# A change to a kernel

A Trainium2 kernel in raw Bass. Each change is traced through the code before it is run; then its result is given, and at the end why.

## The inputs

From the reference program:

~~~python
kernel_name = 'mk_adj_ffn_d1_adj_r2_6334aa'
_drawn_inputs = setup_inputs
def setup_inputs(seed: int=0):
    np.random.seed(seed)
    _w = jnp.asarray
    def _rec_inputs():
        import jax
        import jax.numpy as jnp
        _gk = jax.random.key(seed)
        x = -0.0002422 + 1 * jax.random.normal(jax.random.fold_in(_gk, 1), (32, 256, 512), jnp.float32)
        _w = (1.0 + jnp.arange(256, dtype=jnp.float32)) ** (-0.5)
        _w = _w / _w.mean()
        _pij = jnp.clip(0.03125 * _w[:, None] * _w[None, :], 0.0, 1.0)
        _a = jax.random.uniform(jax.random.fold_in(_gk, 2), (32, 256, 256)) < _pij
        adj = _a.astype(jnp.int32)
        return (x, adj)
    x, adj = _rec_inputs()
    def _L0_gnn_setup():
        import jax, jax.numpy as jnp
        import numpy as np
        IN_DIM = 512
        OUT_DIM = 512
        BATCH = 128
        NUM_OBJS = 100
        key = jax.random.key(seed)
        k1, k2, k3, k4, k5 = jax.random.split(key, 5)
        stdv = 1.0 / np.sqrt(OUT_DIM)
        feature = jax.random.normal(k1, (BATCH, NUM_OBJS, IN_DIM), dtype=jnp.float32)
        graph = jax.random.randint(k2, (BATCH, NUM_OBJS, NUM_OBJS), 0, 2, dtype=jnp.int32)
        weight = jax.random.uniform(k3, (IN_DIM, OUT_DIM), dtype=jnp.float32, minval=-stdv, maxval=stdv)
        wq = jax.random.uniform(k4, (IN_DIM, OUT_DIM), dtype=jnp.float32, minval=-stdv, maxval=stdv)
        wk = jax.random.uniform(k5, (IN_DIM, OUT_DIM), dtype=jnp.float32, minval=-stdv, maxval=stdv)
        return {'feature': feature, 'graph': graph, 'weight': weight, 'wq': wq, 'wk': wk}
    _L0_gnn_all = _L0_gnn_setup()
    _L0_gnn_in = {k: v for k, v in _L0_gnn_all.items() if k in ('weight', 'wq', 'wk')}
    del _L0_gnn_all
    def _L0_ffn_setup():
        import jax, jax.numpy as jnp
        import numpy as np
        CAPACITY_FACTOR = 0.5
        NUM_HEADS = 16
        key = jax.random.key(seed)
        ks = jax.random.split(key, 6)
        B, N, D = (4, 2048, 512)
        s = 1.0 / np.sqrt(D)
        return {'token_inputs': jax.random.normal(ks[0], (B, N, D), jnp.float32), 'Wg': jax.random.normal(ks[1], (D, 1), jnp.float32) * s, 'Wq': jax.random.normal(ks[2], (D, D), jnp.float32) * s, 'Wk': jax.random.normal(ks[3], (D, D), jnp.float32) * s, 'Wv': jax.random.normal(ks[4], (D, D), jnp.float32) * s, 'Wo': jax.random.normal(ks[5], (D, D), jnp.float32) * s}
    _L0_ffn_all = _L0_ffn_setup()
    _L0_ffn_in = {k: v for k, v in _L0_ffn_all.items() if k in ('Wg', 'Wq', 'Wk', 'Wv', 'Wo')}
    del _L0_ffn_all
    return {'x': x, 'adj': adj, 'L0_gnn_weight': _L0_gnn_in['weight'], 'L0_gnn_wq': _L0_gnn_in['wq'], 'L0_gnn_wk': _L0_gnn_in['wk'], 'L0_ffn_Wg': _L0_ffn_in['Wg'], 'L0_ffn_Wq': _L0_ffn_in['Wq'], 'L0_ffn_Wk': _L0_ffn_in['Wk'], 'L0_ffn_Wv': _L0_ffn_in['Wv'], 'L0_ffn_Wo': _L0_ffn_in['Wo']}
def setup_inputs(seed=0):
    import zlib
    import numpy as np
    out = dict(_drawn_inputs(seed))
    spreads = {}
    factors = {}
    for name, (base, spread) in spreads.items():
        noise = np.random.default_rng([zlib.crc32(name.encode()), seed]).standard_normal(out[name].shape)
        drawn = base * np.exp(spread * noise) if base else spread * noise
        out[name] = jnp.asarray(drawn.astype(out[name].dtype))
    for name, factor in factors.items():
        out[name] = (out[name] * factor).astype(out[name].dtype)
    return out
~~~

## The kernel

This version passes the check below. Parts that the changes do not touch are left out, as marked.

~~~python
import math
from contextlib import ExitStack
import concourse.bass as bass
from concourse import mybir
def gnn_then_routed_attention(nc, x, adj_t, gnn_w, gnn_wq_t, gnn_wk_t, gate_w, wq, wk, wv, wo, out):
    fp32, fp16, i32 = mybir.dt.float32, mybir.dt.float16, mybir.dt.int32
    ALU, ACT, AX = mybir.AluOpType, mybir.ActivationFunctionType, mybir.AxisListType
    BATCHES, TOKENS, DIM = x.shape
    P = 128
    TC = TOKENS // P
    KC = DIM // P
    PICKED = TOKENS // 2
    HEADS = 16
    DH = DIM // HEADS
    GROUPS = P // DH
    EPS = 1e-5
    TINY = 2.0 ** -126
    FOLD = 2.0 ** -15
    assert PICKED == P and TC == 2 and KC == 4 and GROUPS == KC
    ctx = ExitStack()
    with ctx:
        def sb(name, shape, dt=fp32):
            return ctx.enter_context(nc.sbuf_tensor(name, shape, dt))
        def sem(name):
            return ctx.enter_context(nc.semaphore(name))
        def pair(name, shape):
            return [sb(f"{name}_hi", shape, fp16), sb(f"{name}_lo", shape, fp16)]
        NW = 7
        W_SLOTS = 5
# ... lines 30 to 42 left out
        unscale_scores = unscale[:, 4:5]
# ... lines 44 to 68 left out
        al_rec = sb("al_rec", [P, TC])
        alpha = pair("alpha", [P, TC, TOKENS])
        y = pair("y", [P, TC, DIM])
        xn2 = sb("xn2", [P, TC, DIM])
        xn2_s = pair("xn2_s", [P, TC, DIM])
        z_junk = sb("z_junk", [P, TC, DIM])
        z = sb("z", [P, TC])
        z_exp = sb("z_exp", [P, TC])
        z_den = sb("z_den", [P, TC])
        gate = sb("gate", [P, TC])
        gate_out = [sb(f"gate_out{i}", [P, TC]) for i in range(2)]
        cmp_junk = sb("cmp_junk", [P, TC, TOKENS], fp16)
        rank = sb("rank", [P, TC])
        pick = sb("pick", [P, TC, PICKED], fp16)
        pick_t = sb("pick_t", [P, TOKENS], fp16)
        sel_t = pair("sel_t", [P, KC, PICKED])
        q_t = pair("q_t", [P, KC, PICKED])
        k_t = pair("k_t", [P, KC, PICKED])
        v = pair("v", [P, HEADS, DH + 1])
        s_max = sb("s_max", [P, HEADS])
        s_bias = sb("s_bias", [P, HEADS])
        e = sb("e", [P, GROUPS, KC, PICKED])
        e_t = pair("e_t", [P, GROUPS, KC, PICKED])
        o_rec = sb("o_rec", [P, HEADS])
        o_norm = sb("o_norm", [P, HEADS, DH])
        o_t = pair("o_t", [P, KC, PICKED])
        proj = pair("proj", [P, DIM])
        banks = [ctx.enter_context(nc.psum_tensor(f"bank{i}", [P, DIM], fp32)) for i in range(8)]
        S, B = banks[:4], banks[4:]
        ps_xqk = [S[0], S[1]]
        ps_ot = S[2]
        ps_z = S[2]
        ps_pick_t = S[2][:, 0:TOKENS // 2].bitcast(fp16)
        ps_proj = S[3]
        ps_alpha = S[3]
        ps_scores = S
        ps_et = S
        ps_out = [B[0], B[1]]
        ps_sel = [B[2], B[3]]
        ps_q, ps_k, ps_v = B[2], B[3], B[0]
        ps_y = [B[1], B[2]]
        ps_xt = [B[0], B[1]]
        ps_msg = [B[1], B[2]]
        ps_o = [B[3], B[0]]
        ps_bound = [B[2], B[2], S[2], B[2]]
        consts_zeroed = sem("consts_zeroed")
# ... lines 115 to 149 left out
        xqk_psum = sem("xqk_psum")
# ... lines 151 to 181 left out
        k_psum = sem("k_psum")
        k_hi_ready = sem("k_hi_ready")
        k_lo_ready = sem("k_lo_ready")
        v_psum = sem("v_psum")
        v_hi_ready = sem("v_hi_ready")
        v_lo_ready = sem("v_lo_ready")
        scores_psum = sem("scores_psum")
        s_max_ready = sem("s_max_ready")
        s_bias_ready = sem("s_bias_ready")
        e_ready = sem("e_ready")
        et_psum = sem("et_psum")
        et_hi_ready = sem("et_hi_ready")
        et_lo_ready = sem("et_lo_ready")
        o_psum = sem("o_psum")
        o_rec_ready = sem("o_rec_ready")
        o_norm_ready = sem("o_norm_ready")
        ot_psum = sem("ot_psum")
        ot_hi_ready = sem("ot_hi_ready")
        ot_lo_ready = sem("ot_lo_ready")
        proj_psum = sem("proj_psum")
        proj_hi_ready = sem("proj_hi_ready")
        proj_lo_ready = sem("proj_lo_ready")
        out_psum = sem("out_psum")
        out_ready = sem("out_ready")
        gate_row_loaded = sem("gate_row_loaded")
        w_loaded = [sem(f"w{i}_loaded") for i in range(NW)]
        x_loaded = [sem(f"x_loaded{i}") for i in range(2)]
        adj_loaded = [sem(f"adj_loaded{i}") for i in range(2)]
        out_stored = [sem(f"out_stored{i}") for i in range(2)]
        WGROUPS = [(0, 2), (2, 3), (3, 6), (6, NW)]
        x_view = x.rearrange("b (c p) d -> b p c d", p=P)
        adj_view = adj_t.rearrange("b (c p) n -> b p c n", p=P)
        out_view = out.rearrange("b (c p) d -> b p c d", p=P)
        def periods(engine, period):
            period(0, 0, 0, gnn=True, attn=False, tail=False, nxt=True)
            period(1, 0, 1, gnn=True, attn=True, tail=False, nxt=True)
            with engine.Fori(1, BATCHES // 2 - 1) as half:
                period(half * 2, half, 0, gnn=True, attn=True, tail=True, nxt=True)
                period(half * 2 + 1, half, 1, gnn=True, attn=True, tail=True, nxt=True)
            end = BATCHES // 2
            period(BATCHES - 2, end - 1, 0, gnn=True, attn=True, tail=True, nxt=True)
            period(BATCHES - 1, end - 1, 1, gnn=True, attn=True, tail=True, nxt=False)
            period(BATCHES, end, 0, gnn=False, attn=True, tail=True, nxt=False)
            period(BATCHES + 1, end, 1, gnn=False, attn=False, tail=True, nxt=False)
        def first(t):
            return isinstance(t, int) and t == 0
        def second(t):
            return isinstance(t, int) and t == 1
        def slot(half, par, back):
            return (par - back) % 2, half + (par - back) // 2
# ... lines 232 to 234 left out
            def load_x(b, buf):
                sp.dma_start(x_in[buf][:, :, :], x_view[b]).then_inc(x_loaded[buf], 16)
            def load_adj(b, buf):
                sp.dma_start(adj_in[buf][:, :, :], adj_view[b]).then_inc(adj_loaded[buf], 16)
            def load_w(i, w):
                sp.dma_start(w_raw[:, i % W_SLOTS, :].rearrange("p (k n) -> p k n", k=KC),
                             w.rearrange("(k p) n -> p k n", p=P)).then_inc(w_loaded[i], 16)
# ... lines 242 to 253 left out
            def period(t, half, par, gnn, attn, tail, nxt):
                if nxt and attn:
                    sp.wait_ge(x_mid_ready, (t - 1) * TC + TC)
                    load_x(t + 1, slot(half, par, -1)[0])
                if tail:
                    sp.wait_ge(out_ready, (t - 2) * TC + TC)
                    buf = slot(half, par, 2)[0]
                    sp.dma_start(out_view[t - 2], x_mid[buf][:, :, :]).then_inc(out_stored[buf], 16)
                if gnn and not (isinstance(t, int) and t + 2 >= BATCHES):
                    sp.wait_ge(al_masked_ready, t + 1)
                    load_adj(t + 2, slot(half, par, -2)[0])
            periods(sp, period)
            for buf in range(2):
                sp.wait_ge(out_stored[buf], 16 * (BATCHES // 2))
        @block.gpsimd
        def _(pool):
            pool.memset(half_neg[:, :], -0.5).then_inc(consts_zeroed, 1)
            pool.memset(eps[:, :], EPS).then_inc(consts_zeroed, 1)
            pool.memset(ident[:, :], 0.0).then_inc(consts_zeroed, 1)
            pool.memset(ident16[:, :], 0.0).then_inc(consts_zeroed, 1)
            pool.memset(tie[:, :, :], 0.0).then_inc(consts_zeroed, 1)
            pool.memset(v[1][:, :, :], 0.0).then_inc(consts_zeroed, 1)
            pool.memset(v[0][:, :, :], 1.0).then_inc(consts_zeroed, 1)
            pool.wait_ge(consts_zeroed, 7)
            for m in (ident, ident16):
                pool.affine_select(out=m[:, :], in_=m[:, :], compare_op=ALU.not_equal, fill=1.0, base=0,
                                   pattern=[[-1, P]], channel_multiplier=1).then_inc(consts_ready, 1)
            pool.memset(ones[:, :], 1.0).then_inc(consts_ready, 1)
            pool.iota(rank_row[:, :], pattern=[[1, P]], base=0, channel_multiplier=0,
                      allow_small_or_imprecise_dtypes=True).then_inc(consts_ready, 1)
            pool.affine_select(out=tie[:, :, :], in_=tie[:, :, :], compare_op=ALU.is_ge, fill=-TINY, base=0,
                               pattern=[[-P, TC], [1, TOKENS]], channel_multiplier=-1)\
                .then_inc(consts_ready, 1)
            def inverse_std(n, b, moments_ready, var_ready, rstd_ready):
                pool.wait_ge(moments_ready, b * TC + TC)
                pool.tensor_tensor(var_eps[n][:, :], moments[n][:, :, 1], eps[:, :], ALU.add)\
                    .then_inc(var_ready, 1)
                pool.wait_ge(var_ready, b + 1)
                pool.tensor_tensor(rstd[n][:, :], var_eps[n][:, :], half_neg[:, :], ALU.pow)\
                    .then_inc(rstd_ready, 1)
            def weight_low(i):
                pool.wait_ge(w_hi_ready, min(i + 1, NW))
                pool.tensor_tensor(w_split[i][1][:, :, :].rearrange("p k n -> p (k n)"), w_raw[:, i % W_SLOTS, :],
                                   w_split[i][0][:, :, :].rearrange("p k n -> p (k n)"), ALU.subtract)\
                    .then_inc(w_low_by_pool, 1)
            inverse_std(0, 0, moments1_ready, var1_ready, rstd1_ready)
            weight_low(2)
            def period(t, half, par, gnn, attn, tail, nxt):
                if attn:
                    inverse_std(1, t - 1, moments2_ready, var2_ready, rstd2_ready)
                    for c in range(TC):
                        pool.wait_ge(xn2_hi_ready, (t - 1) * TC + c + 1)
                        pool.tensor_tensor(xn2_s[1][:, c, :], xn2[:, c, :], xn2_s[0][:, c, :], ALU.subtract)\
                            .then_inc(xn2_lo_ready, 1)
                if second(t):
                    weight_low(4)
                if nxt:
                    inverse_std(0, t + 1, moments1_ready, var1_ready, rstd1_ready)
                if second(t):
                    weight_low(5)
                    pool.wait_ge(w_hi_ready, NW)
                    pool.tensor_scalar(w_raw[:, 6 % W_SLOTS, :], w_raw[:, 6 % W_SLOTS, :], w_scale[:, 6:7], None,
                                       ALU.mult).then_inc(w_scaled_by_pool, 1)
                    pool.wait_ge(w_scaled_by_pool, 1)
                    weight_low(6)
            periods(pool, period)
        @block.scalar
        def _(act):
            def high(dst, src, psum_sem, count, done, scale=1.0):
                act.wait_ge(psum_sem, count)
                act.activation(dst, src, ACT.Copy, scale=scale).then_inc(done, 1)
            def weight_high(i, k0, k1):
                act.activation(w_split[i][0][:, k0:k1, :].rearrange("p k n -> p (k n)"),
                               w_raw[:, i % W_SLOTS, k0 * DIM:k1 * DIM],
                               ACT.Copy, scale=w_scale[:, i:i + 1]).then_inc(w_hi_ready, 1)
            def scale_weight(i, g):
                act.wait_ge(w_scale_ready, g + 1)
                act.activation(w_raw[:, i % W_SLOTS, :], w_raw[:, i % W_SLOTS, :], ACT.Copy,
                               scale=w_scale[:, i:i + 1]).then_inc(w_scaled_ready, 1)
            def scaled_weight_high(i):
                act.wait_ge(w_scaled_ready, max(1, i - 2))
                act.activation(w_split[i][0][:, :, :].rearrange("p k n -> p (k n)"), w_raw[:, i % W_SLOTS, :],
                               ACT.Copy).then_inc(w_hi_ready, 1)
            def gnn_qk_high(k):
                high(gnn_qk[0][:, k, :], S[k][:, :], qk_psum, k + 1, qk_hi_ready, scale=FOLD)
            act.wait_ge(w_scale_ready, 1)
            weight_high(0, 0, KC // 2)
            weight_high(0, KC // 2, KC)
            gnn_qk_high(0)
            for i in range(2):
                high(xn_t[0][0][:, 2 * i:2 * i + 2, :].rearrange("p k n -> p (k n)"), ps_xt[i][:, :],
                     xt_psum, i + 1, xt_hi_ready)
            for k in range(1, KC):
                gnn_qk_high(k)
            scale_weight(2, 1)
            scaled_weight_high(2)
            def period(t, half, par, gnn, attn, tail, nxt):
                g, a, f = t, t - 1, t - 2
                if tail:
                    high(o_t[0][:, :, :].rearrange("p k n -> p (k n)"), ps_ot[:, :], ot_psum, f + 1, ot_hi_ready)
                def xqk_high(i):
                    high(xqk_t[0][:, 2 * i:2 * i + 2, :].rearrange("p k n -> p (k n)"), ps_xqk[i][:, :],
                         xqk_psum, g * 2 + i + 1, xqk_hi_ready)
                if gnn:
                    xqk_high(0)
                if second(t):
                    act.wait_ge(w_scale_ready, 3)
                    weight_high(3, 0, KC)
                    xqk_high(1)
                if attn:
                    for c in range(TC):
                        act.wait_ge(xn2_ready, a * TC + c + 1)
                        act.activation(xn2_s[0][:, c, :], xn2[:, c, :], ACT.Copy).then_inc(xn2_hi_ready, 1)
                    act.wait_ge(z_ready, a * TC + TC)
                    act.activation(z_exp[:, :], z[:, :], ACT.Exp, scale=-1.0).then_inc(z_exp_ready, 1)
                if second(t):
                    scale_weight(4, 2)
# ... lines 371 to 375 left out
                if attn:
                    if tail:
                        act.wait_ge(out_psum, f * TC + TC)
                    high(pick_t[:, :], ps_pick_t, pick_psum, a + 1, pick_t_ready)
                    high(sel_t[0][:, :, :].rearrange("p k n -> p (k n)"), ps_sel[0][:, :],
# ... lines 381 to 384 left out
                if attn:
                    high(q_t[0][:, :, :].rearrange("p k n -> p (k n)"), ps_q[:, :], q_psum, a + 1, q_hi_ready)
                    high(k_t[0][:, :, :].rearrange("p k n -> p (k n)"), ps_k[:, :], k_psum, a + 1, k_hi_ready)
                def xt_high():
                    for i in range(2):
                        high(xn_t[1 - par][0][:, 2 * i:2 * i + 2, :].rearrange("p k n -> p (k n)"), ps_xt[i][:, :],
                             xt_psum, (g + 1) * 2 + i + 1, xt_hi_ready)
                if nxt and not first(t):
                    xt_high()
                if gnn:
                    act.wait_ge(al_bias_ready, g + 1)
                    for c in range(TC):
                        act.activation(al_exp[:, c, :], al_relu[:, c, :], ACT.Exp, bias=al_bias[:, c:c + 1],
                                       scale=unscale_alpha, accum_out=al_sum[:, c:c + 1]).then_inc(al_exp_ready, 1)
                def exponentials(i):
                    act.wait_ge(s_bias_ready, a * GROUPS + i + 1)
                    for j in range(KC):
                        h = 4 * i + j
                        last = act.activation(e[:, i, j, :], ps_scores[i][:, j * P:j * P + P], ACT.Exp,
                                              bias=s_bias[:, h:h + 1], scale=unscale_scores)
                    last.then_inc(e_ready, 1)
                def y_high(c):
                    high(y[0][:, c, :], ps_y[c][:, :], y_psum, g * TC + c + 1, y_hi_ready)
                if second(t):
                    act.wait_ge(w_scale_ready, 4)
                    weight_high(6, 0, KC)
                if attn:
                    exponentials(0)
                    exponentials(1)
                    high(v[0][:, :, 0:DH], ps_v[:, :].rearrange("p (h d) -> p h d", d=DH),
                         v_psum, a + 1, v_hi_ready)
                    exponentials(2)
                if gnn:
                    y_high(0)
                if attn:
                    exponentials(3)
                if gnn:
                    y_high(1)
                if first(t):
                    xt_high()
                if attn:
                    for i in range(GROUPS):
                        high(e_t[0][:, i, :, :].rearrange("p k n -> p (k n)"), ps_et[i][:, :],
                             et_psum, a * GROUPS + i + 1, et_hi_ready)
            periods(act, period)
        @block.vector
        def _(dve):
            def low(dst, src, hi, hi_sem, count, done, scale=None):
                dve.wait_ge(hi_sem, count)
                if scale is None:
                    ins = dve.tensor_tensor(dst, src, hi, ALU.subtract)
                else:
                    ins = dve.scalar_tensor_tensor(out=dst, in0=src, scalar=scale, in1=hi,
                                                   op0=ALU.mult, op1=ALU.subtract)
                ins.then_inc(done, 1)
            def weight_maximum(i):
                dve.wait_ge(w_loaded[i], 16)
                dve.tensor_reduce(w_max[:, i:i + 1], w_raw[:, i % W_SLOTS, :], AX.X, ALU.max,
                                  apply_absolute_value=True).then_inc(w_max_ready, 1)
            def weight_tops(g):
                lo, up = WGROUPS[g]
                n = up - lo
                dve.wait_ge(w_top_psum, g + 1)
                dve.tensor_reduce(w_top[0:n, g:g + 1], ps_bound[g][0:n, 0:P], AX.X, ALU.max)\
                    .then_inc(w_top_ready, 1)
                dve.wait_ge(w_top_ready, g + 1)
                dve.tensor_scalar(w_diag[0:n, g, 0:n], ident[0:n, 0:n], w_top[0:n, g:g + 1], None, ALU.mult)\
                    .then_inc(w_diag_ready, 1)
            def weight_scales(g):
# ... lines 454 to 461 left out
                dve.wait_ge(w_pow_ready, g + 1)
                dve.reciprocal(w_rec[:, lo:up], w_pow[:, lo:up]).then_inc(w_rec_ready, 1)
                dve.wait_ge(w_rec_ready, g + 1)
                dve.tensor_scalar(w_scale[:, lo:up], w_rec[:, lo:up], 32.0, None, ALU.mult)\
                    .then_inc(w_scale_ready, 1)
            def weight_low(i, hi_sem, count, k0=0, k1=KC):
                low(w_split[i][1][:, k0:k1, :].rearrange("p k n -> p (k n)"),
                    w_raw[:, i % W_SLOTS, k0 * DIM:k1 * DIM],
                    w_split[i][0][:, k0:k1, :].rearrange("p k n -> p (k n)"), hi_sem, count, w_lo_ready,
                    scale=w_scale[:, i:i + 1])
            def gnn_qk_low(k):
                low(gnn_qk[1][:, k, :], S[k][:, :], gnn_qk[0][:, k, :], qk_hi_ready, k + 1, qk_lo_ready, scale=FOLD)
            def statistics_of(n, c, src, stats_ready):
                dve.bn_stats(stats[n][:, c, :], src[:, c, :]).then_inc(stats_ready, 1)
            def moments_of(n, moments_ready):
                dve.drain()
                for c in range(TC):
                    dve.bn_aggr(moments[n][:, c, :], stats[n][:, c, :]).then_inc(moments_ready, 1)
            def normalise(n, dst, src, b, rstd_ready, done):
                dve.wait_ge(rstd_ready, b + 1)
                for c in range(TC):
                    dve.tensor_scalar(dst[:, c, :], src[:, c, :], moments[n][:, c, 0:1], rstd[n][:, c:c + 1],
                                      ALU.subtract, ALU.mult).then_inc(done, 1)
            def xt_low(b, buf):
                for i in range(2):
                    low(xn_t[buf][1][:, 2 * i:2 * i + 2, :].rearrange("p k n -> p (k n)"), ps_xt[i][:, :],
                        xn_t[buf][0][:, 2 * i:2 * i + 2, :].rearrange("p k n -> p (k n)"),
                        xt_hi_ready, b * 2 + i + 1, xt_lo_ready)
# ... lines 490 to 518 left out
            def period(t, half, par, gnn, attn, tail, nxt):
                g, a, f = t, t - 1, t - 2
                buf_g, _ = slot(half, par, 0)
                buf_a, half_a = slot(half, par, 1)
                buf_f, _ = slot(half, par, 2)
                if attn:
                    if tail:
                        dve.wait_ge(out_stored[buf_a], half_a * 16)
                    for c in range(TC):
                        dve.wait_ge(msg_psum, a * TC + c + 1)
                        dve.scalar_tensor_tensor(out=x_mid[buf_a][:, c, :], in0=ps_msg[c][:, :], scalar=unscale_w,
                                                 in1=x_in[buf_a][:, c, :], op0=ALU.mult, op1=ALU.add)\
                            .then_inc(x_mid_ready, 1)
                if tail:
                    for i in range(2):
                        dve.wait_ge(o_psum, f * 2 + i + 1)
                        dve.reciprocal(o_rec[:, 8 * i:8 * i + 8],
                                       ps_o[i][:, 0:8 * (DH + 1)].rearrange("p (h d) -> p h d", d=DH + 1)[:, :, DH])\
                            .then_inc(o_rec_ready, 1)
                    for i in range(2):
                        dve.wait_ge(o_rec_ready, f * 2 + i + 1)
                        dve.tensor_tensor(
                            o_norm[:, 8 * i:8 * i + 8, :],
                            ps_o[i][:, 0:8 * (DH + 1)].rearrange("p (h d) -> p h d", d=DH + 1)[:, :, 0:DH],
                            o_rec[:, 8 * i:8 * i + 8].unsqueeze(2).to_broadcast([P, 8, DH]),
                            ALU.mult).then_inc(o_norm_ready, 1)
                if attn:
                    dve.wait_ge(x_mid_ready, a * TC + TC)
                    for c in range(TC):
                        statistics_of(1, c, x_mid[buf_a], stats2_ready)
                    moments_of(1, moments2_ready)
                if second(t):
                    weight_scales(2)
                    dve.scalar_tensor_tensor(out=unscale[:, 4:5], in0=w_pow[:, 3:4],
                                             scalar=1.0 / (1024.0 * math.sqrt(DH)), in1=w_pow[:, 4:5],
                                             op0=ALU.mult, op1=ALU.mult).then_inc(unscale_ready, 1)
                if tail:
                    low(o_t[1][:, :, :].rearrange("p k n -> p (k n)"), ps_ot[:, :],
                        o_t[0][:, :, :].rearrange("p k n -> p (k n)"), ot_hi_ready, f + 1, ot_lo_ready)
                if attn:
                    normalise(1, xn2, x_mid[buf_a], a, rstd2_ready, xn2_ready)
                    for c in range(TC):
                        dve.wait_ge(xn2_ready, a * TC + c + 1)
                        dve.scalar_tensor_tensor(out=z_junk[:, c, :], in0=xn2[:, c, :], scalar=1.0,
                                                 in1=gate_row[:, :], op0=ALU.mult, op1=ALU.mult,
                                                 accum_out=z[:, c:c + 1]).then_inc(z_ready, 1)
                def xqk_low(i):
                    low(xqk_t[1][:, 2 * i:2 * i + 2, :].rearrange("p k n -> p (k n)"), ps_xqk[i][:, :],
                        xqk_t[0][:, 2 * i:2 * i + 2, :].rearrange("p k n -> p (k n)"),
                        xqk_hi_ready, g * 2 + i + 1, xqk_lo_ready)
# ... lines 569 to 572 left out
                if attn:
                    dve.wait_ge(z_psum, a + 1)
                    for c in range(TC):
                        dve.scalar_tensor_tensor(out=cmp_junk[:, c, :], in0=ps_z[:, 0:TOKENS], scalar=z[:, c:c + 1],
                                                 in1=tie[:, c, :], op0=ALU.subtract, op1=ALU.is_gt,
                                                 accum_out=rank[:, c:c + 1]).then_inc(rank_ready, 1)
                    for c in range(TC):
                        dve.wait_ge(rank_ready, a * TC + c + 1)
# ... lines 581 to 586 left out
                if attn:
                    dve.wait_ge(z_exp_ready, a + 1)
                    dve.tensor_scalar(z_den[:, :], z_exp[:, :], 1.0, None, ALU.add).then_inc(z_den_ready, 1)
                    if second(t):
                        weight_low(3, w_hi_ready, 4)
# ... lines 592 to 594 left out
                    dve.wait_ge(z_den_ready, a + 1)
                    dve.reciprocal(gate[:, :], z_den[:, :]).then_inc(gate_ready, 1)
                def output_gate():
                    dve.wait_ge(gate_ready, a + 1)
                    dve.tensor_scalar(gate_out[buf_a][:, :], gate[:, :], unscale_out, None, ALU.mult)\
                        .then_inc(gate_out_ready, 1)
                if attn and not second(t):
                    output_gate()
                if tail:
                    for c in range(TC):
                        dve.wait_ge(out_psum, f * TC + c + 1)
                        dve.scalar_tensor_tensor(out=x_mid[buf_f][:, c, :], in0=ps_out[c][:, :],
                                                 scalar=gate_out[buf_f][:, c:c + 1], in1=x_mid[buf_f][:, c, :],
                                                 op0=ALU.mult, op1=ALU.add).then_inc(out_ready, 1)
                if nxt:
                    buf_n, half_n = slot(half, par, -1)
# ... lines 611 to 625 left out
                if gnn:
# ... lines 627 to 633 left out
                    for c in range(TC):
                        dve.tensor_scalar(al_relu[:, c, :], al_masked[:, c, :], 0.0, None, ALU.max, ALU.max,
                                          accum_out=al_max[:, c:c + 1]).then_inc(al_relu_ready, 1)
                    dve.wait_ge(al_relu_ready, g * TC + TC)
                    dve.tensor_scalar(al_bias[:, :], al_max[:, :], unscale_alpha, -1.0, ALU.mult, ALU.mult)\
# ... lines 639 to 651 left out
                if attn:
                    dve.wait_ge(scores_psum, a + 1)
                    for i in range(GROUPS):
                        dve.tensor_reduce(s_max[:, 4 * i:4 * i + 4],
                                          ps_scores[i][:, :].rearrange("p (j n) -> p j n", n=P), AX.X, ALU.max)\
                            .then_inc(s_max_ready, 1)
                        dve.wait_ge(s_max_ready, a * GROUPS + i + 1)
                        dve.tensor_scalar(s_bias[:, 4 * i:4 * i + 4], s_max[:, 4 * i:4 * i + 4], unscale_scores, -1.0,
                                          ALU.mult, ALU.mult).then_inc(s_bias_ready, 1)
                if gnn:
                    dve.wait_ge(al_exp_ready, g * TC + TC)
                    dve.reciprocal(al_rec[:, :], al_sum[:, :]).then_inc(al_rec_ready, 1)
                    dve.wait_ge(al_rec_ready, g + 1)
                    for c in range(TC):
                        dve.tensor_scalar(alpha[0][:, c, :], al_exp[:, c, :], al_rec[:, c:c + 1], None, ALU.mult)\
                            .then_inc(alpha_hi_ready, 1)
                    for c in range(TC):
                        low(alpha[1][:, c, :], al_exp[:, c, :], alpha[0][:, c, :], alpha_hi_ready,
                            g * TC + c + 1, alpha_lo_ready, scale=al_rec[:, c:c + 1])
                if attn:
                    low(v[1][:, :, 0:DH], ps_v[:, :].rearrange("p (h d) -> p h d", d=DH), v[0][:, :, 0:DH],
                        v_hi_ready, a + 1, v_lo_ready)
                if gnn:
                    for c in range(TC):
                        low(y[1][:, c, :], ps_y[c][:, :], y[0][:, c, :], y_hi_ready, g * TC + c + 1, y_lo_ready)
                if first(t):
                    xt_low(g + 1, 1 - par)
                    weight_maximum(5)
                    weight_tops(2)
                if attn:
                    for i in range(GROUPS):
                        low(e_t[1][:, i, :, :].rearrange("p k n -> p (k n)"), ps_et[i][:, :],
                            e_t[0][:, i, :, :].rearrange("p k n -> p (k n)"), et_hi_ready,
                            a * GROUPS + i + 1, et_lo_ready)
            dve.wait_ge(unscale_ready, 2)
            dve.wait_ge(gate_row_loaded, 16)
            periods(dve, period)
        @block.tensor
        def _(pe):
            PASSES = ((0, 0), (0, 1), (1, 0))
            def product(dst, steps, lhs, rhs, passes=range(3)):
                for n in passes:
                    l, r = PASSES[n]
                    for k in range(steps):
                        last = pe.matmul(dst, lhs(l, k), rhs(r, k), start=(n == 0 and k == 0),
                                         stop=(n == 2 and k == steps - 1))
                return last
            def weight_rows(g):
                lo, up = WGROUPS[g]
                pe.transpose(ps_bound[g][0:up - lo, 0:P], w_max[:, lo:up], ident[:, :]).then_inc(w_top_psum, 1)
            def weight_bounds(g):
                lo, up = WGROUPS[g]
                n = up - lo
                pe.wait_ge(w_diag_ready, g + 1)
                pe.matmul(ps_bound[g][:, P:P + n], ones[0:n, :], w_diag[0:n, g, 0:n], start=True, stop=True)\
                    .then_inc(w_bound_psum, 1)
            def transpose_x(b):
                pe.wait_ge(xn_ready, b * TC + TC)
                for i in range(2):
                    for k in (2 * i, 2 * i + 1):
                        for c in range(TC):
                            at = (k % 2) * TOKENS + c * P
                            last = pe.transpose(ps_xt[i][:, at:at + P], xn[:, c, k * P:k * P + P], ident[:, :])
                    last.then_inc(xt_psum, 1)
            pe.wait_ge(consts_ready, 5)
            pe.wait_ge(w_max_ready, 2)
            weight_rows(0)
            weight_bounds(0)
            def gnn_qk_product(k, passes):
                return product(S[k][:, :], KC, lambda p, o: w_split[0][p][:, o, k * P:k * P + P],
                               lambda p, o: w_split[1][p][:, o, :], passes)
# ... lines 723 to 739 left out
            def head_scores(tiles, groups):
                for j in tiles:
                    for n, (l, r) in enumerate(PASSES):
                        for i in groups:
                            rows = slice(i * DH, i * DH + DH)
                            last = pe.matmul(ps_scores[i][:, j * P:j * P + P], q_t[l][rows, j, :], k_t[r][rows, j, :],
                                             start=(n == 0), stop=(n == 2))
                return last
            def project(passes):
                return product(ps_proj[:, :], KC, lambda p, k: o_t[p][:, k, :],
                               lambda p, k: w_split[6][p][:, k, :], passes)
            def period(t, half, par, gnn, attn, tail, nxt):
                g, a, f = t, t - 1, t - 2
                x_t = xn_t[par]
                def xqk(j, passes=range(3)):
                    return product(ps_xqk[j // 2][:, (j % 2) * TOKENS:(j % 2 + 1) * TOKENS], KC,
                                   lambda p, k: gnn_qk[p][:, k, j * P:j * P + P], lambda p, k: x_t[p][:, k, :],
                                   passes)
                def scores_t(m):
                    return product(ps_alpha[:, m * TOKENS:(m + 1) * TOKENS], KC,
                                   lambda p, k: x_t[p][:, k, m * P:m * P + P], lambda p, k: xqk_t[p][:, k, :])
                if gnn:
                    pe.wait_ge(xt_lo_ready, g * 2 + 2)
                    if first(t):
                        xqk(0, range(2))
                        pe.wait_ge(qk_lo_ready, KC)
                        xqk(0, (2,))
                    else:
                        xqk(0)
                    if second(t):
                        weight_bounds(2)
                if tail:
                    pe.wait_ge(o_norm_ready, f * 2 + 2)
                    for k in range(KC):
                        last = pe.transpose(ps_ot[:, k * P:k * P + P],
                                            o_norm[:, :, :].rearrange("p h d -> p (h d)")[:, k * P:k * P + P],
                                            ident[:, :])
                    last.then_inc(ot_psum, 1)
                if gnn:
                    xqk(1).then_inc(xqk_psum, 1)
                    xqk(2)
                if tail:
                    pe.wait_ge(ot_lo_ready, f + 1)
                    project(range(2))
                if second(t):
                    xqk(3).then_inc(xqk_psum, 1)
                if attn:
                    pe.wait_ge(z_ready, a * TC + TC)
                    for c in range(TC):
                        last = pe.transpose(ps_z[:, c * P:c * P + P], z[:, c:c + 1].to_broadcast([P, P]), ident[:, :])
                    last.then_inc(z_psum, 1)
                if tail:
                    project((2,)).then_inc(proj_psum, 1)
                if gnn and not second(t):
                    xqk(3).then_inc(xqk_psum, 1)
                if second(t):
                    pe.wait_ge(xqk_lo_ready, g * 2 + 2)
                    scores_t(0)
                def pick_part(p):
                    for k in range(KC):
                        for c in range(TC):
                            last = pe.matmul(ps_sel[p][:, k * P:k * P + P], xn2_s[p][:, c, k * P:k * P + P],
                                             pick[:, c, :], start=(c == 0), stop=(c == TC - 1))
                    last.then_inc(sel_psum, 1)
                if attn:
                    pe.wait_ge(pick_ready, a * TC + TC)
                    for c in range(TC):
                        last = pe.transpose(ps_pick_t[:, c * P:c * P + P], pick[:, c, :], ident16[:, :])
                    last.then_inc(pick_psum, 1)
                    pe.wait_ge(xn2_hi_ready, a * TC + TC)
                    pick_part(0)
                if tail:
                    pe.wait_ge(proj_lo_ready, f + 1)
                    for c in range(TC):
                        for p in range(2):
                            last = pe.matmul(ps_out[c][:, :], pick_t[:, c * P:c * P + P], proj[p][:, :],
                                             start=(p == 0), stop=(p == 1))
                        last.then_inc(out_psum, 1)
                if attn:
                    pe.wait_ge(xn2_lo_ready, a * TC + TC)
# ... lines 820 to 825 left out
                if attn:
                    pe.wait_ge(sel_hi_ready, a + 1)
                    pe.wait_ge(sel_lo_ready, a + 1)
                    for w, ps, done in ((3, ps_q, q_psum), (4, ps_k, k_psum)):
# ... lines 830 to 833 left out
                        for j in range(KC):
                            last = product(ps[:, j * P:j * P + P], KC, lambda p, k: w_split[w][p][:, k, j * P:j * P + P],
                                           lambda p, k: sel_t[p][:, k, :])
                        last.then_inc(done, 1)
                if gnn and not second(t):
                    scores_t(1).then_inc(alpha_psum, 1)
# ... lines 840 to 843 left out
                if attn:
# ... lines 845 to 854 left out
                    last = head_scores(range(2, KC), range(GROUPS))
                    last.then_inc(scores_psum, 1)
                    if second(t):
                        weight_bounds(3)
# ... lines 859 to 866 left out
                if gnn:
# ... lines 868 to 873 left out
                    for m in range(TC):
                        product(ps_y[m][:, :], KC, lambda p, k: x_t[p][:, k, m * P:m * P + P],
                                lambda p, k: w_split[2][p][:, k, :]).then_inc(y_psum, 1)
                    if first(t):
                        pe.wait_ge(y_lo_ready, 1)
                        transpose_x(g + 1)
                if attn:
                    for i in range(GROUPS):
                        pe.wait_ge(e_ready, a * GROUPS + i + 1)
                        for j in range(KC):
                            last = pe.transpose(ps_et[i][:, j * P:j * P + P], e[:, i, j, :], ident[:, :])
                        last.then_inc(et_psum, 1)
                if gnn:
                    pe.wait_ge(y_lo_ready, g * TC + TC)
                    pe.wait_ge(alpha_lo_ready, g * TC + TC)
                    if first(t):
                        pe.wait_ge(xt_lo_ready, (g + 1) * 2 + 2)
                    for c in range(TC):
                        product(ps_msg[c][:, :], TC, lambda p, m: alpha[p][:, m, c * P:c * P + P],
                                lambda p, m: y[p][:, m, :]).then_inc(msg_psum, 1)
                if first(t):
                    pe.wait_ge(w_max_ready, 6)
                    weight_rows(2)
                if attn:
                    pe.wait_ge(et_lo_ready, a * GROUPS + GROUPS)
                    pe.wait_ge(v_lo_ready, a + 1)
                    for i in range(2):
                        for h in range(8 * i, 8 * i + 8):
                            at = (h - 8 * i) * (DH + 1)
                            last = product(ps_o[i][:, at:at + DH + 1], 1,
                                           lambda p, k: e_t[p][:, h % GROUPS, h // GROUPS, :],
                                           lambda p, k: v[p][:, h, :])
                        last.then_inc(o_psum, 1)
                if second(t):
                    pe.wait_ge(w_low_by_pool, 4)
            periods(pe, period)
_NAMES = ["x", "adj_t", "gnn_w", "gnn_wq_t", "gnn_wk_t", "gate_w", "wq", "wk", "wv", "wo"]
def kernel(x, adj, L0_gnn_weight, L0_gnn_wq, L0_gnn_wk, L0_ffn_Wg, L0_ffn_Wq, L0_ffn_Wk, L0_ffn_Wv, L0_ffn_Wo):
    import numpy as _np
    import concourse.bacc as _bacc
    from concourse import mybir as _mybir
    from concourse.bass_utils import run_bass_kernel_spmd as _run
    given = [
        _np.asarray(x), _np.asarray(adj).transpose(0, 2, 1), _np.asarray(L0_gnn_weight),
        _np.asarray(L0_gnn_wq).T, _np.asarray(L0_gnn_wk).T, _np.asarray(L0_ffn_Wg).reshape(-1),
        _np.asarray(L0_ffn_Wq), _np.asarray(L0_ffn_Wk), _np.asarray(L0_ffn_Wv), _np.asarray(L0_ffn_Wo),
    ]
    nc = _bacc.Bacc("TRN2", target_bir_lowering=False, num_devices=1)
    arrays, args = {}, []
    for name, a in zip(_NAMES, given):
        a = _np.ascontiguousarray(a)
        arrays[f"in_{name}"] = a
        args.append(nc.dram_tensor(f"in_{name}", a.shape, _mybir.dt.from_np(a.dtype), kind="ExternalInput").ap())
    args.append(nc.dram_tensor("out_0", given[0].shape, _mybir.dt.float32, kind="ExternalOutput").ap())
# ... lines 928 to 931 left out
~~~

## The check

Each version is built for the chip and then run in the instruction-level simulator with its race detector on. The run must end, and the outputs must be finite and agree with the reference within bounds. A version can fail by a data race, a semaphore race, a deadlock, NaN or inf, wrong values, a read of memory that it has not written, or a refusal by the build. The simulator fills memory that was never written with NaN and refuses most reads of bytes that still belong to an earlier tile.

## Change 1, to the kernel above

~~~diff
--- before.py
+++ after.py
@@ -84,12 +84,15 @@
         sel_t = pair("sel_t", [P, KC, PICKED])
         q_t = pair("q_t", [P, KC, PICKED])
         k_t = pair("k_t", [P, KC, PICKED])
-        v = pair("v", [P, HEADS, DH + 1])
+        v = sb("v", [P, HEADS, 2, DH], fp16)
         s_max = sb("s_max", [P, HEADS])
         s_bias = sb("s_bias", [P, HEADS])
         e = sb("e", [P, GROUPS, KC, PICKED])
         e_t = pair("e_t", [P, GROUPS, KC, PICKED])
+        e_sum = sb("e_sum", [P, HEADS])
         o_rec = sb("o_rec", [P, HEADS])
+        o_cross = sb("o_cross", [P, HEADS, DH])
+        o_sum = sb("o_sum", [P, HEADS, DH])
         o_norm = sb("o_norm", [P, HEADS, DH])
         o_t = pair("o_t", [P, KC, PICKED])
         proj = pair("proj", [P, DIM])
@@ -194,6 +197,8 @@
         et_lo_ready = sem("et_lo_ready")
         o_psum = sem("o_psum")
         o_rec_ready = sem("o_rec_ready")
+        o_cross_ready = sem("o_cross_ready")
+        o_sum_ready = sem("o_sum_ready")
         o_norm_ready = sem("o_norm_ready")
         ot_psum = sem("ot_psum")
         ot_hi_ready = sem("ot_hi_ready")
@@ -272,9 +277,7 @@
             pool.memset(ident[:, :], 0.0).then_inc(consts_zeroed, 1)
             pool.memset(ident16[:, :], 0.0).then_inc(consts_zeroed, 1)
             pool.memset(tie[:, :, :], 0.0).then_inc(consts_zeroed, 1)
-            pool.memset(v[1][:, :, :], 0.0).then_inc(consts_zeroed, 1)
-            pool.memset(v[0][:, :, :], 1.0).then_inc(consts_zeroed, 1)
-            pool.wait_ge(consts_zeroed, 7)
+            pool.wait_ge(consts_zeroed, 5)
             for m in (ident, ident16):
                 pool.affine_select(out=m[:, :], in_=m[:, :], compare_op=ALU.not_equal, fill=1.0, base=0,
                                    pattern=[[-1, P]], channel_multiplier=1).then_inc(consts_ready, 1)
@@ -350,6 +353,11 @@
             def period(t, half, par, gnn, attn, tail, nxt):
                 g, a, f = t, t - 1, t - 2
                 if tail:
+                    for i in range(2):
+                        act.wait_ge(o_psum, f * 2 + i + 1)
+                        act.activation(o_cross[:, 8 * i:8 * i + 8, :],
+                                       ps_o[i][:, :].rearrange("p (h s d) -> p h s d", s=2, d=DH)[:, :, 1, :],
+                                       ACT.Copy).then_inc(o_cross_ready, 1)
                     high(o_t[0][:, :, :].rearrange("p k n -> p (k n)"), ps_ot[:, :], ot_psum, f + 1, ot_hi_ready)
                 def xqk_high(i):
                     high(xqk_t[0][:, 2 * i:2 * i + 2, :].rearrange("p k n -> p (k n)"), ps_xqk[i][:, :],
@@ -400,8 +408,10 @@
                     act.wait_ge(s_bias_ready, a * GROUPS + i + 1)
                     for j in range(KC):
                         h = 4 * i + j
+                        head = GROUPS * j + i
                         last = act.activation(e[:, i, j, :], ps_scores[i][:, j * P:j * P + P], ACT.Exp,
-                                              bias=s_bias[:, h:h + 1], scale=unscale_scores)
+                                              bias=s_bias[:, h:h + 1], scale=unscale_scores,
+                                              accum_out=e_sum[:, head:head + 1])
                     last.then_inc(e_ready, 1)
                 def y_high(c):
                     high(y[0][:, c, :], ps_y[c][:, :], y_psum, g * TC + c + 1, y_hi_ready)
@@ -411,7 +421,7 @@
                 if attn:
                     exponentials(0)
                     exponentials(1)
-                    high(v[0][:, :, 0:DH], ps_v[:, :].rearrange("p (h d) -> p h d", d=DH),
+                    high(v[:, :, 0, :], ps_v[:, :].rearrange("p (h d) -> p h d", d=DH),
                          v_psum, a + 1, v_hi_ready)
                     exponentials(2)
                 if gnn:
@@ -531,15 +541,15 @@
                             .then_inc(x_mid_ready, 1)
                 if tail:
                     for i in range(2):
-                        dve.wait_ge(o_psum, f * 2 + i + 1)
-                        dve.reciprocal(o_rec[:, 8 * i:8 * i + 8],
-                                       ps_o[i][:, 0:8 * (DH + 1)].rearrange("p (h d) -> p h d", d=DH + 1)[:, :, DH])\
-                            .then_inc(o_rec_ready, 1)
+                        dve.wait_ge(o_cross_ready, f * 2 + i + 1)
+                        dve.tensor_tensor(o_sum[:, 8 * i:8 * i + 8, :],
+                                          ps_o[i][:, :].rearrange("p (h s d) -> p h s d", s=2, d=DH)[:, :, 0, :],
+                                          o_cross[:, 8 * i:8 * i + 8, :], ALU.add).then_inc(o_sum_ready, 1)
                     for i in range(2):
-                        dve.wait_ge(o_rec_ready, f * 2 + i + 1)
+                        dve.wait_ge(o_sum_ready, f * 2 + i + 1)
+                        dve.wait_ge(o_rec_ready, f + 1)
                         dve.tensor_tensor(
-                            o_norm[:, 8 * i:8 * i + 8, :],
-                            ps_o[i][:, 0:8 * (DH + 1)].rearrange("p (h d) -> p h d", d=DH + 1)[:, :, 0:DH],
+                            o_norm[:, 8 * i:8 * i + 8, :], o_sum[:, 8 * i:8 * i + 8, :],
                             o_rec[:, 8 * i:8 * i + 8].unsqueeze(2).to_broadcast([P, 8, DH]),
                             ALU.mult).then_inc(o_norm_ready, 1)
                 if attn:
@@ -669,7 +679,7 @@
                         low(alpha[1][:, c, :], al_exp[:, c, :], alpha[0][:, c, :], alpha_hi_ready,
                             g * TC + c + 1, alpha_lo_ready, scale=al_rec[:, c:c + 1])
                 if attn:
-                    low(v[1][:, :, 0:DH], ps_v[:, :].rearrange("p (h d) -> p h d", d=DH), v[0][:, :, 0:DH],
+                    low(v[:, :, 1, :], ps_v[:, :].rearrange("p (h d) -> p h d", d=DH), v[:, :, 0, :],
                         v_hi_ready, a + 1, v_lo_ready)
                 if gnn:
                     for c in range(TC):
@@ -679,6 +689,8 @@
                     weight_maximum(5)
                     weight_tops(2)
                 if attn:
+                    dve.wait_ge(e_ready, a * GROUPS + GROUPS)
+                    dve.reciprocal(o_rec[:, :], e_sum[:, :]).then_inc(o_rec_ready, 1)
                     for i in range(GROUPS):
                         low(e_t[1][:, i, :, :].rearrange("p k n -> p (k n)"), ps_et[i][:, :],
                             e_t[0][:, i, :, :].rearrange("p k n -> p (k n)"), et_hi_ready,
@@ -768,6 +780,8 @@
                         xqk(0)
                     if second(t):
                         weight_bounds(2)
+                if gnn:
+                    xqk(1, range(1))
                 if tail:
                     pe.wait_ge(o_norm_ready, f * 2 + 2)
                     for k in range(KC):
@@ -776,7 +790,7 @@
                                             ident[:, :])
                     last.then_inc(ot_psum, 1)
                 if gnn:
-                    xqk(1).then_inc(xqk_psum, 1)
+                    xqk(1, range(1, 3)).then_inc(xqk_psum, 1)
                     xqk(2)
                 if tail:
                     pe.wait_ge(ot_lo_ready, f + 1)
@@ -899,10 +913,11 @@
                     pe.wait_ge(v_lo_ready, a + 1)
                     for i in range(2):
                         for h in range(8 * i, 8 * i + 8):
-                            at = (h - 8 * i) * (DH + 1)
-                            last = product(ps_o[i][:, at:at + DH + 1], 1,
-                                           lambda p, k: e_t[p][:, h % GROUPS, h // GROUPS, :],
-                                           lambda p, k: v[p][:, h, :])
+                            at = (h - 8 * i) * 2 * DH
+                            pe.matmul(ps_o[i][:, at:at + 2 * DH], e_t[0][:, h % GROUPS, h // GROUPS, :],
+                                      v[:, h, :, :].rearrange("p s d -> p (s d)"), start=True, stop=False)
+                            last = pe.matmul(ps_o[i][:, at:at + DH], e_t[1][:, h % GROUPS, h // GROUPS, :],
+                                             v[:, h, 0, :], start=False, stop=True)
                         last.then_inc(o_psum, 1)
                 if second(t):
                     pe.wait_ge(w_low_by_pool, 4)
~~~

### Trace

1. Hunks in diff order.
   - Buffers: `v` becomes one fp16 [P,16,2,32] tensor. New fp32 `e_sum` [P,16], `o_cross` and `o_sum` [P,16,32].
   - New semaphores `o_cross_ready`, `o_sum_ready`.
   - Pool: two memsets of `v` removed, `consts_zeroed` wait 7 to 5.
   - ACT tail: copies the second half of each head in `ps_o[i]` (B[3], B[0]) to `o_cross`.
   - ACT `exponentials`: `accum_out=e_sum[:, head:head+1]`, `head = GROUPS*j+i`.
   - ACT and DVE `v` high and low: now `v[:, :, 0, :]` and `v[:, :, 1, :]`.
   - DVE tail: `o_sum` from PSUM plus `o_cross`, then `o_norm` from SBUF, with `o_rec_ready` waited at f+1.
   - DVE attn: `o_rec` reciprocal of `e_sum` after `e_ready`.
   - PE: `xqk(1)` split into pass 0 and passes 1,2 around the o_norm transposes; output product now one 64-column and one 32-column matmul per head.

2. Constants. The remaining memsets that increment `consts_zeroed` are `half_neg`, `eps`, `ident`, `ident16`, `tie`: five, so the wait of 5 is met exactly. The removed ones-column in `v` supplied the denominator; `e_sum` replaces it. The zero column was only the low half of that ones-column. All 1024 elements per partition of the new `v` are written by the ACT high and DVE low before PE's `pe.wait_ge(v_lo_ready, a + 1)`. The DVE low waits on `v_hi_ready`, so that one wait covers both halves.

3. Does `e_sum` carry the right head? `e[:, i, j, :]` is later used as `e_t[p][:, h % GROUPS, h // GROUPS, :]`, so i = h%4 and j = h//4, and h = 4j+i. For i=1, j=2 the column is 9; PE head 9 reads group 1, slot 2. They agree. All 16 columns are covered by i, j in 0..3. The bias keeps `4*i+j`, matching `s_bias[:, 4*i:4*i+4]`. The sum runs over 128 keys, the free dimension; the value is the fp32 sum of e, which the high plus low halves represent closely.

4. Are `e_sum` and `o_rec` ordered? `last.then_inc(e_ready, 1)` fires once per group on the fourth activation; the Trainium skill states ScalarE's queue is strict FIFO, and this last activation also completes its accumulator output. DVE waits a*4+4: at t=1, a=0, the value is 4, the whole set. The next writes of `e_sum` come in period t+1, after ACT waits on `s_bias_ready`, which DVE increments there, past the reciprocal in its in-order queue. `o_rec_ready` counts 1 per attn period: after a=0 it is 1, and the tail in t=2 has f=0 and waits 1. In the last period t=33 (BATCHES=32), f=31 waits 32, the increment of a=31 in t=32. The explicit semaphore covers the same-engine read after write, which DRAIN does not make safe.

5. Can the new `e_ready` wait stall? ACT issues exponentials 0 to 2, `y_high(0)`, exponentials 3, `y_high(1)`. With gnn, DVE has already waited for both `y_hi_ready` counts before reaching the reciprocal, and `y_high(1)` follows exponentials 3. In t=32 without gnn, all `s_bias` increments precede it on DVE. ACT needs nothing that DVE issues after the reciprocal until `et_psum`, which PE produces from `e_ready` alone apart from its earlier work. No cycle.

6. Output matmuls. Offsets are 0, 64, ..., 448; the last ends at 512 fp32, precisely one 2 KiB bank. For each head the first matmul has `start=True`, which clears the bank's bits and sets its 64 columns; the second adds onto columns at..at+31, whose bits were just set. Head h+1's start clears bits of head h, but head h gets no more adds and data survive. Result: first half is hi·hi + lo·hi, second is hi·lo: the three terms of PASSES. No matmul with `stop=True` writes the cross columns; the Trainium skill's PSUM page says `last_mm` has no observable effect, and the read follows completion, so this closes for the chip.

7. Does the wider footprint overwrite a live value? In B[0], `ps_v` is released by the `v_lo_ready` wait, printed before the loop. In B[3], `ps_k` and `ps_sel[1]` are earlier occupants in the period; `ps_k` feeds the scores, whose probabilities pass through ACT and DVE before `et_lo_ready`. Its low half is taken under partly omitted lines. No printed tenant sits beside `ps_o` in columns 264..511 at that time.

8. Bank conflicts in the tail. ACT reads B[3] after o_psum 2f+1 and B[0] after 2f+2. DVE reads the same bank only after the matching `o_cross_ready`, so ACT and DVE never meet there: while DVE reads B[3], ACT reads B[0]. PE reuses either bank only after `pe.wait_ge(o_norm_ready, f * 2 + 2)`, and each o_norm follows o_sum, which follows o_cross. The printed PE work before that wait goes to S[0] and, at t=1 (no tail), S[2].

9. Reuse of `o_cross`. ACT's next write waits for the next `o_psum`, which PE raises after `et_lo_ready` from DVE, later on DVE than the old o_sum reads. `o_sum` has DVE as only reader and writer, with `o_sum_ready` before the read: 2f+i+1. `o_norm` keeps its gating, since o_cross implies o_psum.

10. Split `xqk(1)`. Pass 0, k=0 starts S[0] columns 256..511; xqk(0) is finished and needs no more adds. The transposes then go to S[2], a different bank, so they do not disturb the bits. Passes 1,2 have start false and stop on n=2,k=3. `xqk_psum` still rises on the last matmul. The S[0] readers of the preceding period were released before xqk(0), which writes that bank first. At t=0, `qk_lo_ready` precedes it.

11. Deadlock at the period head: ACT waits for `o_psum` before anything else in a tail period. PE raises it at the end of the previous period from `et_lo_ready` and `v_lo_ready`, which depend on ACT's previous period only. In t=33 this still holds.

12. Legality: ACT and DVE may read PSUM; o_sum has one PSUM input; outputs are SBUF. The views factor 512 = 8·2·32, and `v[:, h, :, :]` is 64 contiguous fp16. Space: `v` shrinks from 2112 to 2048 bytes, and 64 + 2048 + 2048 are added, a net 4096 per partition. Many allocations (lines 30 to 68) are left out, so the total cannot be formed; this stays open.

13. Forecast: every traced order, count and value closes. The riskiest new access is the ACT and DVE sharing of `ps_o`, closed by `dve.wait_ge(o_cross_ready, f * 2 + i + 1)`. Residual doubt lies in the unseen space total and in the cross columns, which no matmul with `stop=True` writes.

Verdict before the run: it passes the check (chance of passing: 83 in 100).

### Result

The version passed the check.

## Why change 1 passed

A near version was refused by the build:

~~~text
AssertionError: tensor_tensor: in0 and in1 cannot both be in PSUM; an instruction reads at most one non-scalar input from PSUM (copy one to SBUF first)
  line 433, in gnn_then_routed_attention: @block.vector
  line 693, in _: periods(dve, period)
  line 222, in periods: period(half * 2, half, 0, gnn=True, attn=True, tail=True, nxt=True)
  line 539, in period: dve.tensor_tensor(o_sum[:, 8 * i:8 * i + 8, :], parts[:, :, 0, :], parts[:, :, 1, :],
~~~

From that version to this one:

~~~diff
--- before.py
+++ after.py
@@ -92,4 +92,5 @@
         e_sum = sb("e_sum", [P, HEADS])
         o_rec = sb("o_rec", [P, HEADS])
+        o_cross = sb("o_cross", [P, HEADS, DH])
         o_sum = sb("o_sum", [P, HEADS, DH])
         o_norm = sb("o_norm", [P, HEADS, DH])
@@ -197,4 +198,5 @@
         o_psum = sem("o_psum")
         o_rec_ready = sem("o_rec_ready")
+        o_cross_ready = sem("o_cross_ready")
         o_sum_ready = sem("o_sum_ready")
         o_norm_ready = sem("o_norm_ready")
@@ -352,4 +354,9 @@
                 g, a, f = t, t - 1, t - 2
                 if tail:
+                    for i in range(2):
+                        act.wait_ge(o_psum, f * 2 + i + 1)
+                        act.activation(o_cross[:, 8 * i:8 * i + 8, :],
+                                       ps_o[i][:, :].rearrange("p (h s d) -> p h s d", s=2, d=DH)[:, :, 1, :],
+                                       ACT.Copy).then_inc(o_cross_ready, 1)
                     high(o_t[0][:, :, :].rearrange("p k n -> p (k n)"), ps_ot[:, :], ot_psum, f + 1, ot_hi_ready)
                 def xqk_high(i):
@@ -535,8 +542,8 @@
                 if tail:
                     for i in range(2):
-                        dve.wait_ge(o_psum, f * 2 + i + 1)
-                        parts = ps_o[i][:, :].rearrange("p (h s d) -> p h s d", s=2, d=DH)
-                        dve.tensor_tensor(o_sum[:, 8 * i:8 * i + 8, :], parts[:, :, 0, :], parts[:, :, 1, :],
-                                          ALU.add).then_inc(o_sum_ready, 1)
+                        dve.wait_ge(o_cross_ready, f * 2 + i + 1)
+                        dve.tensor_tensor(o_sum[:, 8 * i:8 * i + 8, :],
+                                          ps_o[i][:, :].rearrange("p (h s d) -> p h s d", s=2, d=DH)[:, :, 0, :],
+                                          o_cross[:, 8 * i:8 * i + 8, :], ALU.add).then_inc(o_sum_ready, 1)
                     for i in range(2):
                         dve.wait_ge(o_sum_ready, f * 2 + i + 1)
~~~

The place most easily broken is the sum of the two halves of each head. The matmul with a 64-column moving operand leaves `hi·hi` in the first 32 columns of a head and `hi·lo` in the next 32, and the 32-column matmul after it adds `lo·hi` to the first 32. Both halves lie in the same `ps_o[i]` bank, and they must be added.

The near version added them directly: `dve.tensor_tensor(... parts[:, :, 0, :], parts[:, :, 1, :]`, both PSUM views. The message names exactly that call: "in0 and in1 cannot both be in PSUM". The rule comes from the message and from the Trainium skill's PSUM page, which allows a VectorE instruction at most one PSUM tensor input and says that the second is otherwise read as zeros without an error. A built near version would then likely lose the `hi·lo` term on the chip; not run.

This version lets ScalarE copy the second half to SBUF `o_cross`, so `o_sum` has one PSUM input and one SBUF input. `dve.wait_ge(o_cross_ready, f * 2 + i + 1)` orders the copy before the add, and keeps the two engines from reading one bank at once. The copy itself waits on `o_psum`, so the dropped direct wait is still implied.

The trace in hindsight. Step 12 decided it: "o_sum has one PSUM input". Steps 8 and 13 closed the new line's ordering through `o_cross_ready`.

Step 11 is false where it says `et_lo_ready` and `v_lo_ready` "depend on ACT's previous period only": both are incremented by DVE, in `low(e_t[1]...)` and `low(v[:, :, 1, :]...)`, after ACT's high halves. No cycle follows from this.

The byte count recounts: 64 + 2048 + 2048 added, 64 saved, net 4096. The space total rested on left-out lines; the pass shows that the build found room. Step 7 leans on omitted lines for `ps_k`. The simulator accepted that no matmul with `stop=True` writes the cross columns; for the chip the skill's `last_mm` statement carries that.

To carry over. When a change makes one VectorE instruction combine two parts of a PSUM result, count its PSUM tensor inputs: at most one is allowed. If one part is copied to SBUF first, check that the add is ordered after the copy, as the wait on `o_cross_ready` does here.
